# Full hand-synchronised Bass kernel for two pre-norm graph layers: prologue, Horner passes with fp16 hi/lo operands, interleaved layer-norm chain and semaphore schedule

A Trainium2 kernel in raw Bass, reviewed for correctness before it was run.

## The reference

~~~python
import numpy as np
import jax
import jax.numpy as jnp
def _softmax(x, axis=-1):
    return jax.nn.softmax(x, axis=axis)
def _gelu(x):
    return jax.nn.gelu(x, approximate=True)
def _silu(x):
    return jax.nn.silu(x)
def _sigmoid(x):
    return jax.nn.sigmoid(x)
def _layernorm(x, axis=-1, eps=1e-05):
    m = jnp.mean(x, axis=axis, keepdims=True)
    v = jnp.var(x, axis=axis, keepdims=True)
    return (x - m) / jnp.sqrt(v + eps)
def _scatter_add(tgt, idx, src, axis=0):
    return tgt.at[idx].add(src)
def _segment_sum(src, seg, n):
    return jax.ops.segment_sum(src, seg, n)
kernel_name = 'mk_adj_preln_d2_adj_r2_20bb8a'
def setup_inputs(seed: int=0):
    np.random.seed(seed)
    _w = jnp.asarray
    def _rec_inputs():
        import jax
        import jax.numpy as jnp
        _gk = jax.random.key(seed)
        x = -0.0002928 + 1 * jax.random.normal(jax.random.fold_in(_gk, 1), (8, 1024, 128), jnp.float32)
        _a = jax.random.bernoulli(jax.random.fold_in(_gk, 2), 0.00195312, (1024, 1024))
        _a = jnp.logical_or(_a, jnp.swapaxes(_a, -1, -2))
        _a = jnp.logical_or(_a, jnp.eye(1024, dtype=bool))
        _af = _a.astype(jnp.float32)
        _af = _af * jax.random.uniform(jax.random.fold_in(_gk, 3), (1024, 1024), jnp.float32, 0.05, 1)
        adj = _af
        return (x, adj)
    x, adj = _rec_inputs()
    def _L0_gnn_setup():
        import jax, jax.numpy as jnp
        import numpy as np
        B, N, F_IN, F_OUT, K = (16, 1024, 128, 128, 3)
        def _scaled_laplacian(adj):
            n = adj.shape[0]
            A = adj * (1.0 - jnp.eye(n, dtype=adj.dtype))
            deg = A.sum(axis=1)
            safe = jnp.where(deg > 0, deg, 1.0)
            dinv = jnp.where(deg > 0, 1.0 / jnp.sqrt(safe), 0.0)
            return -(dinv[:, None] * A * dinv[None, :])
        key = jax.random.key(seed)
        k1, k2, k3, _ = jax.random.split(key, 4)
        x = jax.random.normal(k1, (B, N, F_IN), dtype=jnp.float32)
        adj = jax.random.uniform(k2, (N, N), dtype=jnp.float32)
        Ws = jax.random.normal(k3, (K, F_IN, F_OUT), dtype=jnp.float32) / np.float32(np.sqrt(F_IN))
        bias = jnp.zeros((F_OUT,), dtype=jnp.float32)
        return {'x': x, 'adj': adj, 'Ws': Ws, 'bias': bias}
    _L0_gnn_all = _L0_gnn_setup()
    _L0_gnn_in = {k: v for k, v in _L0_gnn_all.items() if k in ('Ws', 'bias')}
    del _L0_gnn_all
    def _L1_gnn_setup():
        import jax, jax.numpy as jnp
        import numpy as np
        from jax import lax
        CONV_ORDER = 3
        def _chebyshev(adj, x, order):
            def step(carry, _):
                nxt = jnp.einsum('ij,bjc->bic', adj, carry)
                return (nxt, nxt)
            _, xs = lax.scan(step, x, None, length=order)
            return jnp.moveaxis(xs, 0, -1)
        key = jax.random.key(seed)
        k1, k2, k3, k4 = jax.random.split(key, 4)
        B, E, C_in, C_out, K, n_adjs = (8, 2048, 128, 128, CONV_ORDER, 2)
        x_1 = jax.random.normal(k1, (B, E, C_in), dtype=jnp.float32)
        adj0 = jax.random.normal(k2, (E, E), dtype=jnp.float32) / np.sqrt(E)
        adj1 = jax.random.normal(k3, (E, E), dtype=jnp.float32) / np.sqrt(E)
        kdim = K * n_adjs + 1
        std = 1.414 * np.sqrt(2.0 / float((C_in + C_out) * kdim))
        weight_1 = std * jax.random.normal(k4, (C_in, C_out, kdim), dtype=jnp.float32)
        return {'x_1': x_1, 'adj0': adj0, 'adj1': adj1, 'weight_1': weight_1}
    _L1_gnn_all = _L1_gnn_setup()
    _L1_gnn_in = {k: v for k, v in _L1_gnn_all.items() if k in ('weight_1',)}
    del _L1_gnn_all
    return {'x': x, 'adj': adj, 'L0_gnn_Ws': _L0_gnn_in['Ws'], 'L0_gnn_bias': _L0_gnn_in['bias'], 'L1_gnn_weight_1': _L1_gnn_in['weight_1']}
def reference(x, adj, L0_gnn_Ws, L0_gnn_bias, L1_gnn_weight_1):
    import jax
    import jax.numpy as jnp
    def _L0_gnn_ref(x, adj, Ws, bias):
        import jax, jax.numpy as jnp
        import numpy as np
        B, N, F_IN, F_OUT, K = (16, 1024, 128, 128, 3)
        def _scaled_laplacian(adj):
            n = adj.shape[0]
            A = adj * (1.0 - jnp.eye(n, dtype=adj.dtype))
            deg = A.sum(axis=1)
            safe = jnp.where(deg > 0, deg, 1.0)
            dinv = jnp.where(deg > 0, 1.0 / jnp.sqrt(safe), 0.0)
            return -(dinv[:, None] * A * dinv[None, :])
        L = _scaled_laplacian(adj)
        Tx0 = x
        out = jnp.einsum('bnf,fo->bno', Tx0, Ws[0])
        Tx1 = jnp.einsum('mn,bnf->bmf', L, Tx0)
        out = out + jnp.einsum('bnf,fo->bno', Tx1, Ws[1])
        for k in range(2, K):
            Tx2 = 2.0 * jnp.einsum('mn,bnf->bmf', L, Tx1) - Tx0
            out = out + jnp.einsum('bnf,fo->bno', Tx2, Ws[k])
            Tx0, Tx1 = (Tx1, Tx2)
        return out + bias
    def _L1_gnn_ref(x_1, adj0, adj1, weight_1):
        import jax, jax.numpy as jnp
        import numpy as np
        from jax import lax
        CONV_ORDER = 3
        def _chebyshev(adj, x, order):
            def step(carry, _):
                nxt = jnp.einsum('ij,bjc->bic', adj, carry)
                return (nxt, nxt)
            _, xs = lax.scan(step, x, None, length=order)
            return jnp.moveaxis(xs, 0, -1)
        parts = [x_1[..., None], _chebyshev(adj0, x_1, CONV_ORDER), _chebyshev(adj1, x_1, CONV_ORDER)]
        x_all = jnp.concatenate(parts, axis=3)
        y_1 = jnp.einsum('bnik,iok->bno', x_all, weight_1)
        return y_1
    h = jnp.maximum(_layernorm(x, axis=-1), 0.0)
    x = x + _L0_gnn_ref(h, adj, L0_gnn_Ws, L0_gnn_bias)
    h = jnp.maximum(_layernorm(x, axis=-1), 0.0)
    x = x + _L1_gnn_ref(h, adj, adj, L1_gnn_weight_1)
    return x
_drawn_inputs = setup_inputs
def setup_inputs(seed=0):
    import zlib
    import numpy as np
    out = dict(_drawn_inputs(seed))
    spreads = {'L0_gnn_bias': (0.0, 0.1)}
    factors = {}
    for name, (base, spread) in spreads.items():
        noise = np.random.default_rng([zlib.crc32(name.encode()), seed]).standard_normal(out[name].shape)
        drawn = base * np.exp(spread * noise) if base else spread * noise
        out[name] = jnp.asarray(drawn.astype(out[name].dtype))
    for name, factor in factors.items():
        out[name] = (out[name] * factor).astype(out[name].dtype)
    return out
~~~

## The kernel

A first version; none has passed the check yet.

The kernel computes both residual graph layers in one launch with G resident in SBUF. Each polynomial in the adjacency is evaluated by Horner's rule: two passes for the Laplacian layer and three for the second layer, whose two equal adjacencies let the weights be summed in advance. Every fp32 operand is scaled by a power of two and split into an fp16 high and low part, so that three fp16 matmuls replace one fp32 matmul. The layer-norm, transpose and weight chain of the next half or layer runs between adjacency products, and layer 1's weights are loaded and prepared late to shorten the prologue.

~~~python
from contextlib import ExitStack
import concourse.bass as bass
from concourse import mybir
F32 = mybir.dt.float32
F16 = mybir.dt.float16
I32 = mybir.dt.int32
ALU = mybir.AluOpType
ACT = mybir.ActivationFunctionType
AX = mybir.AxisListType
ABSMAX = bass.bass_isa.ReduceOp.absmax
P = 128
EXPONENT = 0x7F800000
TINY = 2.0 ** -100
PART = 2.0 ** 14
H_SCALE = 2.0 ** 11
EPS = 1e-5
def build(nc, x, adj, w0, bias, w1, out):
    B, N, F = x.shape
    M = N // P
    HB = B // 2
    HC = HB * F
    NB = [3, 4]
    PAIRS = M // 2
    DIAG = N + P
    J1 = 2 * M
    x_t = x.rearrange("b (m p) f -> m p b f", p=P)
    out_t = out.rearrange("b (m p) f -> m p b f", p=P)
    adj_t = adj.rearrange("(m p) n -> m p n", p=P)
    with ExitStack() as ctx:
        def sb(name, shape, dt=F32):
            return ctx.enter_context(nc.sbuf_tensor(name, shape, dt))
        def sem(name):
            return ctx.enter_context(nc.semaphore(name))
        G = sb("G", [P, 3, M, B * F])
        work = sb("work", [P, M * HC])
        stage = [work[:, u * N:(u + 1) * N] for u in range(2)]
        As = [work[:, (2 + u) * N:(3 + u) * N] for u in range(2)]
        G3 = work[:, :].rearrange("p (m n) -> p m n", m=M)
        Zh = sb("Zh", [P, 2, M, HC], F16)
        Zl = sb("Zl", [P, 2, M, HC], F16)
        ATh_all = sb("ATh", [P, M * DIAG], F16)
        ATl_all = sb("ATl", [P, M * DIAG], F16)
        ATh, ATl = (t[:, 0:M * N].rearrange("p (k m) -> p k m", k=M) for t in (ATh_all, ATl_all))
        ATh_diag, ATl_diag = (t[:, :].rearrange("p (k m) -> p k m", m=DIAG)[:, :, 0:P]
                              for t in (ATh_all, ATl_all))
        ADh = sb("ADh", [P, M, P], F16)
        ADl = sb("ADl", [P, M, P], F16)
        Dg = [sb(f"Dg{u}", [P, P]) for u in range(2)]
        xn = [sb(f"xn{u}", [P, HC]) for u in range(2)]
        hTh = [sb(f"hTh{u}", [P, HC], F16) for u in range(2)]
        hTl = [sb(f"hTl{u}", [P, HC], F16) for u in range(2)]
        w0_in = sb("w0_in", [P, 3, F])
        w1_in = sb("w1_in", [P, F, 7])
        wcat = [w0_in, sb("w1_cat", [P, 4, F])]
        Wh = [sb(f"Wh{i}", [P, NB[i] * F], F16) for i in range(2)]
        Wl = [sb(f"Wl{i}", [P, NB[i] * F], F16) for i in range(2)]
        ident = sb("ident", [P, P])
        offdiag = sb("offdiag", [P, P])
        bias_b = sb("bias_b", [P, F])
        junk = Zl[:, 1, 0:N // HC, :].rearrange("p m n -> p (m n)")
        bn6 = [sb(f"bn6_{u}", [P, HB, 6]) for u in range(2)]
        moments = [sb(f"moments{u}", [P, HB, 2]) for u in range(2)]
        var = [sb(f"var{u}", [P, HB]) for u in range(2)]
        sd = [sb(f"sd{u}", [P, HB]) for u in range(2)]
        r0 = [sb(f"r0_{u}", [P, HB]) for u in range(2)]
        nt = [sb(f"nt{u}", [P, HB]) for u in range(2)]
        rstd = [sb(f"rstd{u}", [P, HB]) for u in range(2)]
        wmax = sb("wmax", [P, 2])
        wgmax = sb("wgmax", [P, 2])
        wscale = sb("wscale", [P, 2])
        wback = sb("wback", [P, 2])
        amax = [sb(f"amax{u}", [P, 1]) for u in range(2)]
        ascale = [sb(f"ascale{u}", [P, 1]) for u in range(2)]
        aback = sb("aback", [P, 2, M])
        rowsum = sb("rowsum", [P, M])
        dvec = sb("dvec", [P, 2, M])
        dt = [sb(f"dt{i}", [P, M]) for i in range(8)]
        tmax = sb("tmax", [P, 2, M])
        dmax = sb("dmax", [P, 2, M])
        hmax = sb("hmax", [P, 2])
        hgmax = sb("hgmax", [P, 2])
        zscale = sb("zscale", [P, 2, M])
        zback = sb("zback", [P, 2])
        alpha = sb("alpha", [P, 2, M])
        pw = sb("pw", [P, 24, 3])
        psA = ctx.enter_context(nc.psum_tensor("psA", [P, 2, 512], F32))
        psT = ctx.enter_context(nc.psum_tensor("psT", [P, 2, 512], F32))
        psW = ctx.enter_context(nc.psum_tensor("psW", [P, HB, 512], F32))
        adj_in = [sem(f"adj_in{u}") for u in range(2)]
        x_in = [sem(f"x_in{u}") for u in range(2)]
        (w_in0, w_in1, bias_in, out_done, consts, w_combined, w_max, w_gmax, w_scale, w_hi, w_lo,
         pow2_step, a_max, a_scale, as_scaled, dg_copied, as_ready, a_sum, at_transposed, at_hi,
         at_done, dinv_step, ln_stats, ln_moments, ln_var, ln_sd, ln_r0, ln_n1, ln_n2, ln_n3,
         ln_rstd, xn_done, xT_done, hT_hi, hT_lo, hw_done, gcols_done, g0_done, bias_added,
         col_max, mm_done, bank_free, hm_step, half_max, half_gmax, scale_ready, z_hi, z_lo,
         diag_hi, diag_lo) = (sem(n) for n in (
            "w_in0 w_in1 bias_in out_done consts w_combined w_max w_gmax w_scale w_hi w_lo "
            "pow2_step a_max a_scale as_scaled dg_copied as_ready a_sum at_transposed at_hi "
            "at_done dinv_step ln_stats ln_moments ln_var ln_sd ln_r0 ln_n1 ln_n2 ln_n3 "
            "ln_rstd xn_done xT_done hT_hi hT_lo hw_done gcols_done g0_done bias_added "
            "col_max mm_done bank_free hm_step half_max half_gmax scale_ready z_hi z_lo "
            "diag_hi diag_lo").split())
        def tile(j, c, m):
            return G[:, j, m, c * HC:(c + 1) * HC]
        def by_batch(ap):
            return ap.rearrange("p (b f) -> p b f", f=F)
        def last_of_chain(layer, c, m):
            return tile(2, c, m) if layer == 0 else G3[:, m, :]
        SOURCE = [lambda c, m: last_of_chain(0, c, m), lambda c, m: tile(1, c, m),
                  lambda c, m: last_of_chain(1, c, m), lambda c, m: tile(2, c, m), lambda c, m: tile(1, c, m)]
        TARGET = [1, 0, 2, 1, 0]
        LAYER = [0, 0, 1, 1, 1]
        block = ctx.enter_context(nc.Block())
        @block.sync
        def _(sp):
            sp.dma_start(w0_in[:, :, :], w0.rearrange("k i o -> i k o")).then_inc(w_in0, 16)
            sp.dma_start(bias_b[:, :], bias.partition_broadcast(P)).then_inc(bias_in, 16)
            with sp.Fori(0, PAIRS) as i:
                for u in range(2):
                    m = 2 * i + u
                    sp.wait_ge(x_in[u], 16 * i)
                    sp.dma_start(by_batch(tile(0, 0, m)), x_t[m, :, 0:HB, :]).then_inc(x_in[u], 16)
                    sp.wait_ge(as_scaled, m + 1)
                    sp.dma_start(stage[u], adj_t[m, :, :]).then_inc(adj_in[u], 16)
            with sp.Fori(0, PAIRS) as i:
                for u in range(2):
                    sp.wait_ge(x_in[u], 16 * i + 16 * PAIRS)
                    sp.dma_start(by_batch(tile(0, 1, 2 * i + u)), x_t[2 * i + u, :, HB:B, :]).then_inc(x_in[u], 16)
            sp.dma_start(w1_in[:, :, :], w1).then_inc(w_in1, 16)
            for c in range(2):
                with sp.Fori(0, M) as m:
                    sp.wait_ge(bank_free, m + (8 + c) * M + 3)
                    sp.dma_start(out_t[m, :, c * HB:(c + 1) * HB, :], by_batch(tile(0, c, m))).then_inc(out_done, 16)
            sp.wait_ge(out_done, 16 * 2 * M)
        @block.gpsimd
        def _(pool):
            nc.gpsimd.memset(ident[:, :], 0.0).then_inc(consts, 1)
            nc.gpsimd.memset(offdiag[:, :], 1.0).then_inc(consts, 1)
            pool.wait_ge(consts, 2)
            for t, v in ((ident, 1.0), (offdiag, 0.0)):
                nc.gpsimd.affine_select(out=t[:, :], in_=t[:, :], compare_op=ALU.not_equal, fill=v, base=0,
                                        pattern=[[-1, P]], channel_multiplier=1).then_inc(consts, 1)
            pool.wait_ge(consts, 4)
            pool.wait_ge(w_max, 1)
            nc.gpsimd.partition_all_reduce(wgmax[:, 0:1], wmax[:, 0:1], P, ABSMAX).then_inc(w_gmax, 1)
            def add_bias(j, c, m):
                pool.wait_ge(xn_done, j + 1)
                nc.gpsimd.tensor_tensor(by_batch(tile(0, c, m)), by_batch(tile(0, c, m)), bias_b[:, :].unsqueeze(1).broadcast_to([P, HB, F]),
                                        ALU.add).then_inc(bias_added, 1)
            nc.gpsimd.memset(wgmax[:, 1:2], 0.0).then_inc(as_scaled, 2)
            pool.wait_ge(bias_in, 16)
            with pool.Fori(0, PAIRS) as i:
                for u in range(2):
                    m = 2 * i + u
                    pool.wait_ge(a_scale, m + 1)
                    pool.wait_ge(at_done, m + 1)
                    nc.gpsimd.tensor_scalar(As[u], stage[u], ascale[u][:, :], None, ALU.mult).then_inc(as_scaled, 1)
                    pool.wait_ge(as_scaled, m + 3)
                    own = As[u][:, bass.ts(m, P)]
                    nc.gpsimd.tensor_copy(Dg[u][:, :], own).then_inc(dg_copied, 1)
                    pool.wait_ge(dg_copied, m + 1)
                    nc.gpsimd.tensor_tensor(own, own, offdiag[:, :], ALU.mult).then_inc(as_ready, 1)
                    add_bias(m, 0, m)
            def reduce_half(q):
                pool.wait_ge(half_max, q + 1)
                c = q % 2
                nc.gpsimd.partition_all_reduce(hgmax[:, c:c + 1], hmax[:, c:c + 1], P, ABSMAX).then_inc(half_gmax, 1)
            reduce_half(0)
            with pool.Fori(0, M) as m:
                add_bias(m + M, 1, m)
            reduce_half(1)
            pool.wait_ge(w_max, 2)
            nc.gpsimd.partition_all_reduce(wgmax[:, 1:2], wmax[:, 1:2], P, ABSMAX).then_inc(w_gmax, 1)
            for q in range(2, 10):
                reduce_half(q)
        @block.scalar
        def _(act):
            def chain_sd(j, u):
                act.wait_ge(ln_var, j + 1)
                nc.scalar.activation(sd[u][:, :], var[u][:, :], ACT.Sqrt).then_inc(ln_sd, 1)
            def chain_hi(j, u):
                act.wait_ge(xT_done, j + 1)
                nc.scalar.activation(hTh[u][:, :], psT[:, 0, :], ACT.Relu).then_inc(hT_hi, 1)
            def chain_columns(j, layer, c, m):
                act.wait_ge(hw_done, j + 1)
                if layer == 1:
                    nc.scalar.activation(by_batch(G3[:, m, :]), psW[:, :, 3 * F:4 * F], ACT.Copy,
                                         scale=wback[:, 1:2])
                for k in (1, 2):
                    last = nc.scalar.activation(by_batch(tile(k, c, m)), psW[:, :, k * F:(k + 1) * F], ACT.Copy,
                                                scale=wback[:, layer:layer + 1])
                last.then_inc(gcols_done, 1)
            def weights_hi(layer):
                act.wait_ge(w_scale, layer + 1)
                nc.scalar.activation(Wh[layer][:, :], wcat[layer][:, :, :].rearrange("p k o -> p (k o)"), ACT.Copy,
                                     scale=wscale[:, layer:layer + 1]).then_inc(w_hi, 1)
            def split_hi(q):
                c = q % 2
                act.wait_ge(scale_ready, q + 1)
                with act.Fori(0, M) as m:
                    nc.scalar.activation(Zh[:, c, m, :], SOURCE[q // 2](c, m), ACT.Copy,
                                         scale=zscale[:, c, bass.ds(m, 1)]).then_inc(z_hi, 1)
            weights_hi(0)
            with act.Fori(0, PAIRS) as i:
                for u in range(2):
                    m = 2 * i + u
                    chain_sd(m, u)
                    act.wait_ge(as_ready, m + 1)
                    nc.scalar.activation(junk, As[u], ACT.Copy,
                                         accum_out=rowsum[:, bass.ds(m, 1)]).then_inc(a_sum, 1)
                    chain_hi(m, u)
                    act.wait_ge(at_transposed, m + 1)
                    nc.scalar.activation(ATh[:, :, bass.ts(m, P)], psA[:, :, :].rearrange("p a (k m) -> p (a k) m", m=P),
                                         ACT.Copy)
                    nc.scalar.activation(ADh[:, m, :], psT[:, 1, 0:P], ACT.Copy).then_inc(at_hi, 1)
                    chain_columns(m, 0, 0, m)
            act.wait_ge(dinv_step, 3)
            nc.scalar.activation(dt[3][:, :], dt[2][:, :], ACT.Sqrt).then_inc(dinv_step, 1)
            split_hi(0)
            with act.Fori(0, PAIRS) as i:
                for u in range(2):
                    j = 2 * i + u + M
                    chain_sd(j, u)
                    chain_hi(j, u)
                    chain_columns(j, 0, 1, 2 * i + u)
            split_hi(1)
            weights_hi(1)
            split_hi(2)
            split_hi(3)
            def follow(c, m, u, j):
                chain_hi(j, 1 - u)
                chain_sd(j + 1, u)
                chain_columns(j, 1, c, m)
            chain_sd(J1, 0)
            for c in range(2):
                if c == 1:
                    chain_hi(J1 + M - 1, 1)
                    chain_sd(J1 + M, 0)
                    chain_columns(J1 + M - 1, 1, 0, M - 1)
                    split_hi(4)
                with act.Fori(0, PAIRS - 1) as i:
                    for u in (1, 0):
                        m = 2 * i + (1 if u else 2)
                        follow(c, m - 1, u, m - 1 + J1 + c * M)
                follow(c, M - 2, 1, M - 2 + J1 + c * M)
            act.wait_ge(mm_done, 4 * M)
            nc.scalar.copy(ATh_diag, ADh[:, :, :]).then_inc(diag_hi, 1)
            chain_hi(J1 + 2 * M - 1, 1)
            chain_columns(J1 + 2 * M - 1, 1, 1, M - 1)
            for q in range(5, 10):
                split_hi(q)
        @block.tensor
        def _(pe):
            def products(q, m, bank, ks):
                c = q % 2
                for k in ks:
                    for a, z in ((ATh, Zh), (ATh, Zl), (ATl, Zh)):
                        last = nc.tensor.matmul(psA[:, bank, :], a[:, k, bass.ts(m, P)], z[:, c, k, :],
                                                start=(k == 0 and z is Zh and a is ATh),
                                                stop=(k == M - 1 and a is ATl))
                if ks[-1] == M - 1:
                    last.then_inc(mm_done, 1)
            def chain_transpose(j, u):
                pe.wait_ge(xn_done, j + 1)
                pe.wait_ge(hT_lo, j)
                for b in range(HB):
                    last = nc.tensor.transpose(psT[:, 0, b * F:(b + 1) * F], xn[u][:, b * F:(b + 1) * F], ident[:, :])
                last.then_inc(xT_done, 1)
            def chain_weights(j, u, layer):
                pe.wait_ge(hT_lo, j + 1)
                pe.wait_ge(g0_done, j)
                n = NB[layer] * F
                for b in range(HB):
                    for h, w in ((hTh, Wh), (hTh, Wl), (hTl, Wh)):
                        last = nc.tensor.matmul(psW[:, b, 0:n], h[u][:, b * F:(b + 1) * F], w[layer][:, :],
                                                start=(h is hTh and w is Wh), stop=(h is hTl))
                last.then_inc(hw_done, 1)
            def slot(q, m, bank, g, chain=()):
                pe.wait_ge(bank_free, g + 1)
                steps = [s for j, u, layer in chain for s in ((chain_transpose, (j, u)), (chain_weights, (j, u, layer)))]
                parts = max(len(steps), 1)
                for n in range(parts):
                    products(q, m, bank, list(range(n * M // parts, (n + 1) * M // parts)))
                    if steps:
                        steps[n][0](*steps[n][1])
            def half_ready(q):
                pe.wait_ge(z_lo, M * (q + 1))
            pe.wait_ge(consts, 4)
            pe.wait_ge(w_lo, 1)
            with pe.Fori(0, PAIRS) as i:
                for u in range(2):
                    m = 2 * i + u
                    chain_transpose(m, u)
                    pe.wait_ge(as_ready, m + 1)
                    pe.wait_ge(at_done, m + 2)
                    for k in range(M):
                        nc.tensor.transpose(psA[:, k // 4, (k % 4) * P:(k % 4 + 1) * P],
                                            As[u][:, k * P:(k + 1) * P], ident[:, :])
                    nc.tensor.transpose(psT[:, 1, 0:P], Dg[u][:, :], ident[:, :]).then_inc(at_transposed, 1)
                    chain_weights(m, u, 0)
            pe.wait_ge(at_done, M + 2)
            half_ready(0)
            with pe.Fori(0, PAIRS // 2) as i:
                for u in range(2):
                    m = 2 * i + u
                    slot(0, m, u, m, [(2 * m + M, 0, 0), (2 * m + M + 1, 1, 0)])
            with pe.Fori(0, PAIRS // 2) as i:
                for u in range(2):
                    m = 2 * i + u + M // 2
                    slot(0, m, u, m)
            half_ready(1)
            with pe.Fori(0, PAIRS) as i:
                for u in range(2):
                    slot(1, 2 * i + u, u, 2 * i + u + M)
            pe.wait_ge(w_lo, 2)
            for c in range(2):
                half_ready(2 + c)
                g0 = (2 + c) * M
                slot(2 + c, 0, 0, g0, [(J1 + M - 1, 1, 1)] if c else [])
                with pe.Fori(0, PAIRS - 1) as i:
                    for u in (1, 0):
                        m = 2 * i + (1 if u else 2)
                        slot(2 + c, m, u, m + g0, [(m - 1 + J1 + c * M, 1 - u, 1)])
                slot(2 + c, M - 1, 1, g0 + M - 1, [(M - 2 + J1 + c * M, 0, 1)])
            pe.wait_ge(diag_hi, 1)
            pe.wait_ge(diag_lo, 1)
            half_ready(4)
            slot(4, 0, 0, 4 * M, [(J1 + 2 * M - 1, 1, 1)])
            with pe.Fori(0, PAIRS - 1) as i:
                for u in (1, 0):
                    m = 2 * i + (1 if u else 2)
                    slot(4, m, u, m + 4 * M)
            slot(4, M - 1, 1, 5 * M - 1)
            for q in range(5, 10):
                half_ready(q)
                with pe.Fori(0, PAIRS) as i:
                    for u in range(2):
                        slot(q, 2 * i + u, u, 2 * i + u + q * M)
        @block.vector
        def _(dve):
            def power_of_two(src, n, call):
                t = pw[:, n, :]
                nc.vector.tensor_scalar(t[:, 0:1], src, TINY, None, ALU.max).then_inc(pow2_step, 1)
                dve.wait_ge(pow2_step, 3 * call + 1)
                nc.vector.tensor_scalar(t[:, 1:2].bitcast(I32), t[:, 0:1].bitcast(I32), EXPONENT, None,
                                        ALU.bitwise_and).then_inc(pow2_step, 1)
                dve.wait_ge(pow2_step, 3 * call + 2)
                nc.vector.reciprocal(t[:, 2:3], t[:, 1:2]).then_inc(pow2_step, 1)
                dve.wait_ge(pow2_step, 3 * call + 3)
                return t[:, 1:2], t[:, 2:3]
            def weights(layer):
                cat = wcat[layer][:, :, :].rearrange("p k o -> p (k o)")
                dve.wait_ge(w_combined, 2 * layer + 2)
                nc.vector.tensor_reduce(wmax[:, layer:layer + 1], cat, AX.X, ALU.max,
                                        apply_absolute_value=True).then_inc(w_max, 1)
                dve.wait_ge(w_gmax, layer + 1)
                p, rp = power_of_two(wgmax[:, layer:layer + 1], layer, layer)
                nc.vector.tensor_scalar(wback[:, layer:layer + 1], p, 1.0 / (PART * H_SCALE), None, ALU.mult)
                nc.vector.tensor_scalar(wscale[:, layer:layer + 1], rp, PART, None, ALU.mult).then_inc(w_scale, 1)
                dve.wait_ge(w_scale, layer + 1)
                dve.wait_ge(w_hi, layer + 1)
                nc.vector.scalar_tensor_tensor(Wl[layer][:, :], cat, wscale[:, layer:layer + 1], Wh[layer][:, :],
                                               ALU.mult, ALU.subtract).then_inc(w_lo, 1)
            def normalise(j, u, c, m):
                src = tile(0, c, m)
                for b in range(HB):
                    last = nc.vector.bn_stats(bn6[u][:, b, :], src[:, b * F:(b + 1) * F])
                last.then_inc(ln_stats, 1)
                dve.wait_ge(ln_stats, j + 1)
                dve.nop(nofuse=True)
                for b in range(HB):
                    last = nc.vector.bn_aggr(moments[u][:, b, :], bn6[u][:, b, :])
                last.then_inc(ln_moments, 1)
                dve.wait_ge(ln_moments, j + 1)
                nc.vector.tensor_scalar(var[u][:, :], moments[u][:, :, 1], EPS, None, ALU.add).then_inc(ln_var, 1)
                dve.wait_ge(ln_sd, j + 1)
                nc.vector.reciprocal(r0[u][:, :], sd[u][:, :]).then_inc(ln_r0, 1)
                dve.wait_ge(ln_r0, j + 1)
                nc.vector.tensor_tensor(nt[u][:, :], r0[u][:, :], var[u][:, :], ALU.mult).then_inc(ln_n1, 1)
                dve.wait_ge(ln_n1, j + 1)
                nc.vector.tensor_tensor(nt[u][:, :], nt[u][:, :], r0[u][:, :], ALU.mult).then_inc(ln_n2, 1)
                dve.wait_ge(ln_n2, j + 1)
                nc.vector.tensor_scalar(nt[u][:, :], nt[u][:, :], -0.5 * H_SCALE, 1.5 * H_SCALE, ALU.mult,
                                        ALU.add).then_inc(ln_n3, 1)
                dve.wait_ge(ln_n3, j + 1)
                nc.vector.tensor_tensor(rstd[u][:, :], nt[u][:, :], r0[u][:, :], ALU.mult).then_inc(ln_rstd, 1)
                dve.wait_ge(ln_rstd, j + 1)
                for b in range(HB):
                    last = nc.vector.tensor_scalar(xn[u][:, b * F:(b + 1) * F], src[:, b * F:(b + 1) * F],
                                                   moments[u][:, b, 0:1], rstd[u][:, b:b + 1],
                                                   ALU.subtract, ALU.mult)
                last.then_inc(xn_done, 1)
            def chain_lo(j, u):
                dve.wait_ge(hT_hi, j + 1)
                nc.vector.scalar_tensor_tensor(hTl[u][:, :], psT[:, 0, :], 0.0, hTh[u][:, :],
                                               ALU.max, ALU.subtract).then_inc(hT_lo, 1)
            def chain_first(j, layer, c, m):
                dve.wait_ge(gcols_done, j + 1)
                if layer == 0:
                    dve.wait_ge(bias_added, j + 1)
                nc.vector.scalar_tensor_tensor(by_batch(tile(0, c, m)), psW[:, :, 0:F], wback[:, layer:layer + 1],
                                               by_batch(tile(0, c, m)), ALU.mult, ALU.add).then_inc(g0_done, 1)
                nc.vector.tensor_reduce(tmax[:, c, bass.ds(m, 1)], last_of_chain(layer, c, m), AX.X, ALU.max,
                                        apply_absolute_value=True).then_inc(col_max, 1)
            def evacuate(q, m, bank, g):
                p, c = q // 2, q % 2
                t = tile(TARGET[p], c, m)
                dve.wait_ge(mm_done, g + 1)
                nc.vector.scalar_tensor_tensor(t, psA[:, bank, :], alpha[:, c, bass.ds(m, 1)], t,
                                               ALU.mult, ALU.add).then_inc(bank_free, 1)
                if p in (0, 2, 3):
                    dve.wait_ge(bank_free, g + 3)
                    nc.vector.tensor_reduce(tmax[:, c, bass.ds(m, 1)], t, AX.X, ALU.max,
                                            apply_absolute_value=True).then_inc(col_max, 1)
            MAXIMA = [M, 5 * M // 2, 3 * M, 4 * M, 5 * M, 6 * M + 1, 7 * M, 8 * M, 9 * M, 10 * M]
            def split_lo(q):
                c, layer = q % 2, LAYER[q // 2]
                dve.wait_ge(col_max, MAXIMA[q])
                nc.vector.tensor_tensor(dmax[:, c, :], tmax[:, c, :], dvec[:, layer, :], ALU.mult).then_inc(hm_step, 1)
                dve.wait_ge(hm_step, 2 * q + 1)
                nc.vector.tensor_reduce(hmax[:, c:c + 1], dmax[:, c, :], AX.X, ALU.max,
                                        apply_absolute_value=True).then_inc(half_max, 1)
                dve.wait_ge(half_gmax, q + 1)
                pq, rp = power_of_two(hgmax[:, c:c + 1], 2 + M + q, 2 + M + q)
                nc.vector.tensor_scalar(zback[:, c:c + 1], pq, 1.0 / PART, None, ALU.mult).then_inc(hm_step, 1)
                nc.vector.tensor_scalar(zscale[:, c, :], dvec[:, layer, :], rp, PART, ALU.mult,
                                        ALU.mult).then_inc(scale_ready, 1)
                dve.wait_ge(hm_step, 2 * q + 2)
                nc.vector.tensor_scalar(alpha[:, c, :], aback[:, layer, :], zback[:, c:c + 1], None, ALU.mult)
                dve.wait_ge(scale_ready, q + 1)
                with dve.Fori(0, M) as m:
                    dve.wait_ge(z_hi, m + M * q + 1)
                    nc.vector.scalar_tensor_tensor(Zl[:, c, m, :], SOURCE[q // 2](c, m), zscale[:, c, bass.ds(m, 1)],
                                                   Zh[:, c, m, :], ALU.mult, ALU.subtract).then_inc(z_lo, 1)
            nc.vector.memset(dvec[:, 1, :], 1.0).then_inc(bank_free, 2)
            nc.vector.memset(tmax[:, :, :], 0.0).then_inc(at_done, 2)
            dve.wait_ge(w_in0, 16)
            nc.vector.tensor_tensor(w0_in[:, 0, :], w0_in[:, 0, :], w0_in[:, 2, :], ALU.subtract).then_inc(w_combined, 1)
            nc.vector.tensor_scalar(w0_in[:, 2, :], w0_in[:, 2, :], 2.0, None, ALU.mult).then_inc(w_combined, 1)
            weights(0)
            with dve.Fori(0, PAIRS) as i:
                for u in range(2):
                    m = 2 * i + u
                    dve.wait_ge(x_in[u], 16 * i + 16)
                    normalise(m, u, 0, m)
                    dve.wait_ge(adj_in[u], 16 * i + 16)
                    nc.vector.tensor_reduce(amax[u][:, :], stage[u], AX.X, ALU.max,
                                            apply_absolute_value=True).then_inc(a_max, 1)
                    dve.wait_ge(a_max, m + 1)
                    p, rp = power_of_two(amax[u][:, :], 2 + u, m + 2)
                    nc.vector.tensor_scalar(aback[:, 1, bass.ds(m, 1)], p, 1.0 / PART, None, ALU.mult)
                    nc.vector.tensor_scalar(ascale[u][:, :], rp, PART, None, ALU.mult).then_inc(a_scale, 1)
                    chain_lo(m, u)
                    dve.wait_ge(at_hi, m + 1)
                    nc.vector.tensor_tensor(ATl[:, :, bass.ts(m, P)], psA[:, :, :].rearrange("p a (k m) -> p (a k) m", m=P),
                                            ATh[:, :, bass.ts(m, P)], ALU.subtract)
                    nc.vector.tensor_tensor(ADl[:, m, :], psT[:, 1, 0:P], ADh[:, m, :], ALU.subtract).then_inc(at_done, 1)
                    chain_first(m, 0, 0, m)
            dve.wait_ge(a_sum, M)
            nc.vector.tensor_tensor(dt[0][:, :], rowsum[:, :], aback[:, 1, :], ALU.mult).then_inc(dinv_step, 1)
            dve.wait_ge(dinv_step, 1)
            nc.vector.tensor_scalar(dt[1][:, :], dt[0][:, :], 0.0, None, ALU.is_gt).then_inc(dinv_step, 1)
            dve.wait_ge(dinv_step, 2)
            nc.vector.tensor_scalar(dt[4][:, :], dt[1][:, :], -1.0, 1.0, ALU.mult, ALU.add).then_inc(hm_step, 1)
            nc.vector.tensor_tensor(dt[5][:, :], dt[0][:, :], dt[1][:, :], ALU.mult).then_inc(hm_step, 1)
            dve.wait_ge(hm_step, 2)
            nc.vector.tensor_tensor(dt[2][:, :], dt[5][:, :], dt[4][:, :], ALU.add).then_inc(dinv_step, 1)
            dve.wait_ge(dinv_step, 4)
            nc.vector.reciprocal(dt[6][:, :], dt[3][:, :]).then_inc(dinv_step, 1)
            dve.wait_ge(dinv_step, 5)
            nc.vector.tensor_tensor(dt[7][:, :], dt[6][:, :], dt[2][:, :], ALU.mult).then_inc(dinv_step, 1)
            dve.wait_ge(dinv_step, 6)
            nc.vector.tensor_tensor(dt[7][:, :], dt[7][:, :], dt[6][:, :], ALU.mult).then_inc(dinv_step, 1)
            dve.wait_ge(dinv_step, 7)
            nc.vector.tensor_scalar(dt[7][:, :], dt[7][:, :], -0.5, 1.5, ALU.mult, ALU.add).then_inc(dinv_step, 1)
            dve.wait_ge(dinv_step, 8)
            nc.vector.tensor_tensor(dt[7][:, :], dt[7][:, :], dt[6][:, :], ALU.mult).then_inc(dinv_step, 1)
            dve.wait_ge(dinv_step, 9)
            nc.vector.tensor_tensor(dvec[:, 0, :], dt[7][:, :], dt[1][:, :], ALU.mult).then_inc(dinv_step, 1)
            dve.wait_ge(dinv_step, 10)
            nc.vector.tensor_tensor(dt[0][:, :], dvec[:, 0, :], aback[:, 1, :], ALU.mult).then_inc(dinv_step, 1)
            dve.wait_ge(dinv_step, 11)
            nc.vector.tensor_scalar(aback[:, 0, :], dt[0][:, :], -1.0, None, ALU.mult).then_inc(dinv_step, 1)
            dve.wait_ge(dinv_step, 12)
            split_lo(0)
            with dve.Fori(0, PAIRS // 2) as i:
                for u in range(2):
                    m = 2 * i + u
                    for v in range(2):
                        j = 2 * m + v + M
                        dve.wait_ge(x_in[v], 16 * m + 16 * PAIRS + 16)
                        normalise(j, v, 1, 2 * m + v)
                        chain_lo(j, v)
                        chain_first(j, 0, 1, 2 * m + v)
                    evacuate(0, m, u, m)
            split_lo(1)
            dve.wait_ge(w_in1, 16)
            nc.vector.tensor_copy(wcat[1][:, 0, :], w1_in[:, :, 0]).then_inc(w_combined, 1)
            nc.vector.tensor_tensor(wcat[1][:, 1:4, :], w1_in[:, :, 1:4].rearrange("p o k -> p k o"),
                                    w1_in[:, :, 4:7].rearrange("p o k -> p k o"), ALU.add).then_inc(w_combined, 1)
            with dve.Fori(0, PAIRS // 2) as i:
                for u in range(2):
                    m = 2 * i + u + M // 2
                    evacuate(0, m, u, m)
            split_lo(2)
            weights(1)
            with dve.Fori(0, PAIRS) as i:
                for u in range(2):
                    evacuate(1, 2 * i + u, u, 2 * i + u + M)
            split_lo(3)
            def follow(c, m, u, g, j):
                chain_lo(j, 1 - u)
                evacuate(2 + c, m, u, g)
                dve.wait_ge(bank_free, g + 3)
                normalise(j + 1, u, c, m)
                chain_first(j, 1, c, m - 1)
            for c in range(2):
                g0 = (2 + c) * M
                if c == 0:
                    evacuate(2, 0, 0, g0)
                    dve.wait_ge(bank_free, g0 + 3)
                    normalise(J1, 0, 0, 0)
                else:
                    chain_lo(J1 + M - 1, 1)
                    evacuate(3, 0, 0, g0)
                    dve.wait_ge(bank_free, g0 + 3)
                    normalise(J1 + M, 0, 1, 0)
                    chain_first(J1 + M - 1, 1, 0, M - 1)
                    split_lo(4)
                with dve.Fori(0, PAIRS - 1) as i:
                    for u in (1, 0):
                        m = 2 * i + (1 if u else 2)
                        follow(c, m, u, m + g0, m - 1 + J1 + c * M)
                follow(c, M - 1, 1, g0 + M - 1, M - 2 + J1 + c * M)
            nc.vector.tensor_copy(ATl_diag, ADl[:, :, :]).then_inc(diag_lo, 1)
            chain_lo(J1 + 2 * M - 1, 1)
            evacuate(4, 0, 0, 4 * M)
            chain_first(J1 + 2 * M - 1, 1, 1, M - 1)
            split_lo(5)
            with dve.Fori(0, PAIRS - 1) as i:
                for u in (1, 0):
                    m = 2 * i + (1 if u else 2)
                    evacuate(4, m, u, m + 4 * M)
            evacuate(4, M - 1, 1, 5 * M - 1)
            split_lo(6)
            for q in range(5, 10):
                with dve.Fori(0, PAIRS) as i:
                    for u in range(2):
                        evacuate(q, 2 * i + u, u, 2 * i + u + q * M)
                if q + 2 < 10:
                    split_lo(q + 2)
_INS = ["x", "adj", "L0_gnn_Ws", "L0_gnn_bias", "L1_gnn_weight_1"]
def kernel(**inputs):
    import numpy as _np
    import concourse.bacc as _bacc
    from concourse import mybir as _mybir
    from concourse.bass_utils import run_bass_kernel_spmd as _run
    nc = _bacc.Bacc("TRN2", target_bir_lowering=False, num_devices=1)
    arrays, args = {}, []
    for name in _INS:
        a = _np.ascontiguousarray(inputs[name])
        arrays[f"in_{name}_dram"] = a
        args.append(nc.dram_tensor(f"in_{name}_dram", a.shape, _mybir.dt.from_np(a.dtype), kind="ExternalInput").ap())
    shape = arrays["in_x_dram"].shape
    args.append(nc.dram_tensor("out_0_dram", shape, _mybir.dt.float32, kind="ExternalOutput").ap())
    build(nc, *args)
    r = _run(nc, [arrays], core_ids=[0])
    return r.results[0]["out_0_dram"]
~~~

## The check

The check is the build for the chip, then a run in the instruction-level simulator with its race detector on. The run must end, and the outputs must be finite and agree with the reference within bounds. The ways it can end:

A. it passes
B. a data race: two accesses to the same memory (SBUF, PSUM or DRAM) that nothing orders, a PSUM bank conflict among them
C. a semaphore race: a wait that different increments can meet, or an increment or clear that is not ordered with a wait and can change what the wait sees
D. deadlock or hang: instructions wait on each other for ever, whether the build finds the cycle, the simulator stops, or the run times out
E. NaN or inf turns up in an output or on the way
F. wrong values: finite, but they differ from the reference by more than the check allows
G. a read of memory that was never written or still holds another tile's data, or an access out of bounds
H. the build refuses the kernel: no space, an operand or instruction that the hardware rules do not allow, or a check of the builder such as low-precision accumulation
I. the chip stops the program with an error

## The review, before the run

**Capacity.** G takes 96 KiB, `work` 16, Zh and Zl 32, the two AT buffers 36. With everything else the total is about 211,800 bytes per partition. The Trainium skill's SBUF page gives about 208 KiB (212,992 bytes) usable, so it fits narrowly. PSUM is 2 + 2 + 4 banks, exactly 8.

**Algebra.** `w0_in[:,0] - w0_in[:,2]`, `W1` and `2*W2` are the right Horner coefficients. Layer 1 sums w[k] and w[k+3]. `ATh_diag` lands at k*1152 = k*N + k*P, the diagonal blocks. Safe.

**Ranges.** A and Z stay below 2^15 and h below about 11.4 * 2^11 = 23,347, all inside fp16. `TINY` guards the reciprocal. Safe.

**Loads.** `as_scaled` starts at 2, so the first two adjacency loads pass. Later ones wait for the `stage` reader. Each `x_in[u]` load waits for the previous one on that semaphore. Safe.

**PSUM.**
- psA in the prologue: PE waits `at_done, m + 2`, with an initial 2. Safe.
- psT bank 0: PE waits `hT_lo, j`, and DVE reads only after `hT_hi`. Safe.
- psW: DVE follows `gcols_done`, and PE waits `g0_done, j`. Safe.
- Passes: `bank_free` starts at 2. PE waits g + 1 and the evacuation's reader waits g + 3. Safe.
- `MAXIMA[1]` = 8 + 4*3 = 20 = 5M/2. Safe.

**`pow2_step`, the least trusted place.** `power_of_two` adds three increments per call and waits for `3 * call + 1`, `+ 2` and `+ 3`. The argument `call` must therefore equal the number of calls already made on DVE. No other instruction increments this semaphore.

The order in the DVE stream is as follows:
- `weights(0)` passes `layer` = 0. It waits for 1, 2, 3 and leaves the count at 3.
- The prologue loop comes next with `power_of_two(amax[u][:, :], 2 + u, m + 2)`. At m = 0 that is call 2, although only one call has been made.
- Its first instruction raises the count to 4, and the next line waits for 3*2 + 1 = 7.

Label 1 belongs to `weights(1)`, which stands after `split_lo(2)`, far below the loop. The numbering would fit if both weight calls came before the loop. DVE is waiting for increments that only its own later instructions can make, so the wait can never be met.

The stall then spreads:
- `a_scale` stays 0, so Pool stops at `pool.wait_ge(a_scale, m + 1)`.
- `as_ready` stays 0, so ACT stops before `junk` and PE stops before the adjacency transposes.
- SP stops at `as_scaled, 3` for m = 2.

All five engines are blocked and the run cannot end.

**Before the stall.** The constants, weights 0 and one `normalise` have run. `consts`, `w_combined`, `w_max`, `w_gmax`, `w_scale`, `w_hi`, `w_lo` and the `ln_*` chain at j = 0 each order their producer and consumer. `wgmax[:, 1:2]` is disjoint from the column DVE reads. No race or unwritten read appears in that stretch.

**Behind the stall.** Two further counts are off:
- `weights(1)` would wait for 4 to 6 on a semaphore already far past that, so its waits would order nothing.
- `hm_step` gets two increments in the dinv code (`dt[4]`, `dt[5]`), yet `split_lo` waits for `2 * q + 1` and `2 * q + 2`, two too low. The read of `dmax` right after its write would be unordered. The skill's VectorE page says the pipeline drain does not make a same-engine read-after-write safe. That would be a race, but it is never reached.

**Build risk.** fp16 matmuls with N ≤ 512, at most one PSUM tensor input per DVE instruction, no Pool access to PSUM and fp32 transposes are all legal. The narrow SBUF margin and the dynamic index expressions leave a small chance of refusal.

A 1%, B 2%, C 3%, D 86%, E 1%, F 1%, G 1%, H 4%, I 1%.

Forecast: D.

## The result

The version deadlocked.

~~~text
DeadlockException: Deadlock detected!
simulate(): machine quiescent with 6 timeline(s) still parked — deadlock:
  core 0 I-224: parked on SemWait { wait: SyncWait { sync_type: semaphore, id: 117, ant_name: Some("a_scale"), wait_mode: sem_ge_reg, wait_value: None, wait_reg: Some("Pool_tmp_221") }, receive_overhead_ns: 8 }
  core 0 I-3667: parked on SemWait { wait: SyncWait { sync_type: semaphore, id: 115, ant_name: Some("pow2_step"), wait_mode: sem_ge_reg, wait_value: None, wait_reg: Some("DVE_tmp_3664") }, receive_overhead_ns: 7 }
  core 0 I-3669: parked on DeviceAcquire { device: Engine { engine: DVE, component: WAIT_STAGE }, role: OTHER, parts: DeviceParts { mask: 65535, mode: 0 } }
  core 0 I-5665: parked on SemWait { wait: SyncWait { sync_type: semaphore, id: 118, ant_name: Some("as_scaled"), wait_mode: sem_ge_reg, wait_value: None, wait_reg: Some("SP_tmp_75") }, receive_overhead_ns: 0 }
  core 0 I-5685: parked on SemWait { wait: SyncWait { sync_type: semaphore, id: 120, ant_name: Some("as_ready"), wait_mode: sem_ge_reg, wait_value: None, wait_reg: Some("Activation_tmp_329") }, receive_overhead_ns: 4 }
  core 0 I-955: parked on SemWait { wait: SyncWait { sync_type: semaphore, id: 120, ant_name: Some("as_ready"), wait_mode: sem_ge_reg, wait_value: None, wait_reg: Some("PE_tmp_945") }, receive_overhead_ns: 12 }
  Core 0: DVE waits for an instruction of its own.
  The program has branches, so an instruction said to be still to come may never run.
  Core 0: DVE is stuck at I-3667 (TensorScalarPtr, kernel.py:345): pow2_step (Sem115) is 4 and must be >= 7. DVE I-3659 (TensorScalarPtr, kernel.py:343) adds 1 on each pass of its loop, and DVE is stuck in that loop at I-3667; 38 more instructions would add to it.
  Core 0: ACT is stuck at I-5685 (FusedRegOps, just before kernel.py:209): as_ready (Sem120) is 0 and must be >= 1. PL I-239 (TensorTensor, kernel.py:162) would add 1, but comes 5 instructions after I-224, where PL is stuck; 1 more instruction would add to it.
  Core 0: SP is stuck at I-5665 (FusedRegOps, just before kernel.py:124): as_scaled (Sem118) is 2 and must be >= 3. PL I-225 (TensorScalarPtr, kernel.py:157) would add 1, but comes 1 instruction after I-224, where PL is stuck; 1 more instruction would add to it.
  Core 0: PL is stuck at I-224 (EventSemaphore, just before kernel.py:157): a_scale (Sem117) is 0 and must be >= 1. DVE I-3682 (TensorScalarPtr, kernel.py:452) would add 1, but comes 6 instructions after I-3667, where DVE is stuck; 1 more instruction would add to it.
[cut]
~~~

## The repair

A later version passed the same check. Against the failing version:

~~~diff
--- before.py
+++ after.py
@@ -82,7 +82,7 @@
         zscale = sb("zscale", [P, 2, M])
         zback = sb("zback", [P, 2])
         alpha = sb("alpha", [P, 2, M])
-        pw = sb("pw", [P, 24, 3])
+        pw = sb("pw", [P, 14, 3])
         psA = ctx.enter_context(nc.psum_tensor("psA", [P, 2, 512], F32))
         psT = ctx.enter_context(nc.psum_tensor("psT", [P, 2, 512], F32))
         psW = ctx.enter_context(nc.psum_tensor("psW", [P, HB, 512], F32))
@@ -90,13 +90,13 @@
         x_in = [sem(f"x_in{u}") for u in range(2)]
         (w_in0, w_in1, bias_in, out_done, consts, w_combined, w_max, w_gmax, w_scale, w_hi, w_lo,
          pow2_step, a_max, a_scale, as_scaled, dg_copied, as_ready, a_sum, at_transposed, at_hi,
-         at_done, dinv_step, ln_stats, ln_moments, ln_var, ln_sd, ln_r0, ln_n1, ln_n2, ln_n3,
+         at_done, dinv_step, deg_parts, ln_stats, ln_moments, ln_var, ln_sd, ln_r0, ln_n1, ln_n2, ln_n3,
          ln_rstd, xn_done, xT_done, hT_hi, hT_lo, hw_done, gcols_done, g0_done, bias_added,
          col_max, mm_done, bank_free, hm_step, half_max, half_gmax, scale_ready, z_hi, z_lo,
          diag_hi, diag_lo) = (sem(n) for n in (
             "w_in0 w_in1 bias_in out_done consts w_combined w_max w_gmax w_scale w_hi w_lo "
             "pow2_step a_max a_scale as_scaled dg_copied as_ready a_sum at_transposed at_hi "
-            "at_done dinv_step ln_stats ln_moments ln_var ln_sd ln_r0 ln_n1 ln_n2 ln_n3 "
+            "at_done dinv_step deg_parts ln_stats ln_moments ln_var ln_sd ln_r0 ln_n1 ln_n2 ln_n3 "
             "ln_rstd xn_done xT_done hT_hi hT_lo hw_done gcols_done g0_done bias_added "
             "col_max mm_done bank_free hm_step half_max half_gmax scale_ready z_hi z_lo "
             "diag_hi diag_lo").split())
@@ -145,6 +145,7 @@
             nc.gpsimd.partition_all_reduce(wgmax[:, 0:1], wmax[:, 0:1], P, ABSMAX).then_inc(w_gmax, 1)
             def add_bias(j, c, m):
                 pool.wait_ge(xn_done, j + 1)
+                pool.nop(nofuse=True)
                 nc.gpsimd.tensor_tensor(by_batch(tile(0, c, m)), by_batch(tile(0, c, m)), bias_b[:, :].unsqueeze(1).broadcast_to([P, HB, F]),
                                         ALU.add).then_inc(bias_added, 1)
             nc.gpsimd.memset(wgmax[:, 1:2], 0.0).then_inc(as_scaled, 2)
@@ -154,11 +155,13 @@
                     m = 2 * i + u
                     pool.wait_ge(a_scale, m + 1)
                     pool.wait_ge(at_done, m + 1)
+                    pool.nop(nofuse=True)
                     nc.gpsimd.tensor_scalar(As[u], stage[u], ascale[u][:, :], None, ALU.mult).then_inc(as_scaled, 1)
                     pool.wait_ge(as_scaled, m + 3)
                     own = As[u][:, bass.ts(m, P)]
                     nc.gpsimd.tensor_copy(Dg[u][:, :], own).then_inc(dg_copied, 1)
                     pool.wait_ge(dg_copied, m + 1)
+                    pool.nop(nofuse=True)
                     nc.gpsimd.tensor_tensor(own, own, offdiag[:, :], ALU.mult).then_inc(as_ready, 1)
                     add_bias(m, 0, m)
             def reduce_half(q):
@@ -354,7 +357,7 @@
                 nc.vector.tensor_reduce(wmax[:, layer:layer + 1], cat, AX.X, ALU.max,
                                         apply_absolute_value=True).then_inc(w_max, 1)
                 dve.wait_ge(w_gmax, layer + 1)
-                p, rp = power_of_two(wgmax[:, layer:layer + 1], layer, layer)
+                p, rp = power_of_two(wgmax[:, layer:layer + 1], layer, layer * (M + 3))
                 nc.vector.tensor_scalar(wback[:, layer:layer + 1], p, 1.0 / (PART * H_SCALE), None, ALU.mult)
                 nc.vector.tensor_scalar(wscale[:, layer:layer + 1], rp, PART, None, ALU.mult).then_inc(w_scale, 1)
                 dve.wait_ge(w_scale, layer + 1)
@@ -363,6 +366,7 @@
                                                ALU.mult, ALU.subtract).then_inc(w_lo, 1)
             def normalise(j, u, c, m):
                 src = tile(0, c, m)
+                dve.nop(nofuse=True)
                 for b in range(HB):
                     last = nc.vector.bn_stats(bn6[u][:, b, :], src[:, b * F:(b + 1) * F])
                 last.then_inc(ln_stats, 1)
@@ -421,7 +425,7 @@
                 nc.vector.tensor_reduce(hmax[:, c:c + 1], dmax[:, c, :], AX.X, ALU.max,
                                         apply_absolute_value=True).then_inc(half_max, 1)
                 dve.wait_ge(half_gmax, q + 1)
-                pq, rp = power_of_two(hgmax[:, c:c + 1], 2 + M + q, 2 + M + q)
+                pq, rp = power_of_two(hgmax[:, c:c + 1], 4 + q, M + 1 + q + (q > 1))
                 nc.vector.tensor_scalar(zback[:, c:c + 1], pq, 1.0 / PART, None, ALU.mult).then_inc(hm_step, 1)
                 nc.vector.tensor_scalar(zscale[:, c, :], dvec[:, layer, :], rp, PART, ALU.mult,
                                         ALU.mult).then_inc(scale_ready, 1)
@@ -447,7 +451,7 @@
                     nc.vector.tensor_reduce(amax[u][:, :], stage[u], AX.X, ALU.max,
                                             apply_absolute_value=True).then_inc(a_max, 1)
                     dve.wait_ge(a_max, m + 1)
-                    p, rp = power_of_two(amax[u][:, :], 2 + u, m + 2)
+                    p, rp = power_of_two(amax[u][:, :], 2 + u, m + 1)
                     nc.vector.tensor_scalar(aback[:, 1, bass.ds(m, 1)], p, 1.0 / PART, None, ALU.mult)
                     nc.vector.tensor_scalar(ascale[u][:, :], rp, PART, None, ALU.mult).then_inc(a_scale, 1)
                     chain_lo(m, u)
@@ -461,9 +465,9 @@
             dve.wait_ge(dinv_step, 1)
             nc.vector.tensor_scalar(dt[1][:, :], dt[0][:, :], 0.0, None, ALU.is_gt).then_inc(dinv_step, 1)
             dve.wait_ge(dinv_step, 2)
-            nc.vector.tensor_scalar(dt[4][:, :], dt[1][:, :], -1.0, 1.0, ALU.mult, ALU.add).then_inc(hm_step, 1)
-            nc.vector.tensor_tensor(dt[5][:, :], dt[0][:, :], dt[1][:, :], ALU.mult).then_inc(hm_step, 1)
-            dve.wait_ge(hm_step, 2)
+            nc.vector.tensor_scalar(dt[4][:, :], dt[1][:, :], -1.0, 1.0, ALU.mult, ALU.add).then_inc(deg_parts, 1)
+            nc.vector.tensor_tensor(dt[5][:, :], dt[0][:, :], dt[1][:, :], ALU.mult).then_inc(deg_parts, 1)
+            dve.wait_ge(deg_parts, 2)
             nc.vector.tensor_tensor(dt[2][:, :], dt[5][:, :], dt[4][:, :], ALU.add).then_inc(dinv_step, 1)
             dve.wait_ge(dinv_step, 4)
             nc.vector.reciprocal(dt[6][:, :], dt[3][:, :]).then_inc(dinv_step, 1)
@@ -498,12 +502,12 @@
             nc.vector.tensor_copy(wcat[1][:, 0, :], w1_in[:, :, 0]).then_inc(w_combined, 1)
             nc.vector.tensor_tensor(wcat[1][:, 1:4, :], w1_in[:, :, 1:4].rearrange("p o k -> p k o"),
                                     w1_in[:, :, 4:7].rearrange("p o k -> p k o"), ALU.add).then_inc(w_combined, 1)
+            weights(1)
             with dve.Fori(0, PAIRS // 2) as i:
                 for u in range(2):
                     m = 2 * i + u + M // 2
                     evacuate(0, m, u, m)
             split_lo(2)
-            weights(1)
             with dve.Fori(0, PAIRS) as i:
                 for u in range(2):
                     evacuate(1, 2 * i + u, u, 2 * i + u + M)
~~~

## Which parts matter

Each of these was run through the same check:

- the repair without its part at lines 157 to 162 (from `nc.gpsimd.tensor_scalar(As[u], stage[u], ascale[u][:, :], None, ALU.mu`) of the failing version: passed the check
- only the part of the repair at lines 85 to 93 (from `pw = sb("pw", [P, 24, 3])`) of the failing version: was refused by the build ("ValueError: not enough values to unpack (expected 51, got 50) /   line 566, in kernel: build(nc, *args) /   line 91, in build: (w_in0, w_in1, bias_in, out_done, consts, w_combined, w_max, w_gmax, w_scale, w_hi, w_lo,")
- only the part of the repair at lines 99 to 148 (from `"at_done dinv_step ln_stats ln_moments ln_var ln_sd ln_r0 ln_n1 ln_n2 `) of the failing version: was refused by the build ("ValueError: too many values to unpack (expected 50) /   line 567, in kernel: build(nc, *args) /   line 91, in build: (w_in0, w_in1, bias_in, out_done, consts, w_combined, w_max, w_gmax, w_scale, w_hi, w_lo,")
- only the part of the repair at lines 424 to 450 (from `pq, rp = power_of_two(hgmax[:, c:c + 1], 2 + M + q, 2 + M + q)`) of the failing version: failed with a data race ("RaceCondition: Single-core race (core 0) / READ(dmax) without proper synchronization with prior op WRITE(dmax) which is DVE instruction #257, but this READ is only synchronized with DVE instructions through #256. / Prior Instruction I-3851 : DVE TensorTensor wait:S[col_max]>=8 out=[dt.float32@dmax_set:[[16, 128], [1, 8]]] in=[dt.float32@tmax_set:[[16, 128], [1, 8]], dt.float32@dvec_set:[[16, 128], [1, 8]]] op=AluOpType.mult  update:S[hm_step]++1")
- the repair without its part at lines 99 to 148 (from `"at_done dinv_step ln_stats ln_moments ln_var ln_sd ln_r0 ln_n1 ln_n2 `) of the failing version: was refused by the build ("ValueError: not enough values to unpack (expected 51, got 50) /   line 569, in kernel: build(nc, *args) /   line 91, in build: (w_in0, w_in1, bias_in, out_done, consts, w_combined, w_max, w_gmax, w_scale, w_hi, w_lo,")
- the repair without its part at lines 357 to 366 (from `p, rp = power_of_two(wgmax[:, layer:layer + 1], layer, layer)`) of the failing version: failed with a data race ("RaceCondition: Single-core race (core 0) / READ(pw) without proper synchronization with prior op WRITE(pw) which is DVE instruction #468, but this READ is only synchronized with DVE instructions through #467. / Prior Instruction I-4322 : DVE TensorScalarPtr wait:S[w_gmax]>=2 out=[dt.float32@pw_set+3:[[42, 128], [1, 1]]] in=[dt.float32@wgmax_set+1:[[2, 128], [1, 1]], 0.0000000000000000000000000000007888609052210118] op0=AluOpType.max reverse0=False op1=AluOpType.bypass reverse1=False apply_transpose=False is_tensor_scalar_addr=False is_scalar_tensor_tenso")

## Why

**The fault.** `power_of_two` adds three increments to `pow2_step` and waits for `3 * call + 1`, `+ 2` and `+ 3`. The argument `call` must therefore equal the number of calls already made on DVE. In the prologue loop the call is `power_of_two(amax[u][:, :], 2 + u, m + 2)`. Before it, DVE has made only the call in `weights(0)`.

`weights(0)` leaves the count at 3. At m = 0 the first instruction of the helper (line 343) raises it to 4. The next wait, carried at line 345, asks for 3 * 2 + 1 = 7. This is the message: "pow2_step (Sem115) is 4 and must be >= 7".

The next increments of `pow2_step` stand in DVE's own stream at or after that wait, so DVE waits for itself. The other engines follow:
- Pool waits before line 157 for `a_scale`, which DVE raises at line 452, after its stuck wait.
- ACT and PE wait for `as_ready`, which Pool raises at line 162, after its stuck wait.
- SP waits for `as_scaled` >= 3, and the count is 2. Pool would raise it at line 157.

**The same numbering further on.** The old labels (0, 1, 2 to 9, 10 to 19) fit a stream with both weight calls first. In the code `weights(1)` comes after `split_lo(2)`. So `split_lo(0)` to `split_lo(2)` carry 10, 11, 12 where 9, 10, 11 calls precede them. Correcting only the loop would leave `split_lo(0)` with a count of 28, waiting for 31 (not run; the `dmax` race described below stands earlier in `split_lo(0)`, so the check would meet that first).

**A second cycle by reading (not run).** In code order, DVE reaches `dve.wait_ge(half_gmax, q + 1)` in `split_lo(2)` before `weights(1)`. Pool reaches `pool.wait_ge(w_max, 2)` before `reduce_half(2)`, and only `weights(1)` makes `w_max` 2. ACT likewise puts `weights_hi(1)` before `split_hi(2)`. The order on DVE disagrees with both.

**What the repair does.**
- `m + 1` in the loop removes the printed deadlock, and `M + 1 + q + (q > 1)` corrects the labels of `split_lo(0)` and `split_lo(1)`. With these two lines alone the run went on to a race on `dmax`.
- That race is a separate fault. The dinv code raised `hm_step` by 2, so `split_lo(0)` found its wait for 1 already met. The semaphore `deg_parts` takes those two increments away. The lines naming it must change together; the part with either name line, run without the other, was refused for an unpack count.
- `layer * (M + 3)` gives `weights(1)` label 11. Without that part the run raced on `pw`, because a wait for 4 to 6 was long satisfied. The part also holds the nop in `normalise`, but the race message names `pw`.
- Moving `weights(1)` before `split_lo(2)` makes label 11 of `weights(1)` and label 12 of `split_lo(2)` true; labels 13 to 19 fit either place. It also removes the second cycle.

These lines cure the counts; they do not hide them. After them the sequence is 0, 1 to 8, 9, 10, 11, 12 to 19, matching the code order.

**What has nothing to do with it.** The two nops at lines 157 to 162 are not needed to pass this check: the repair passed without them. `pw` with 14 rows and the row index `4 + q` only save space (by reading).

**Not settled.** No run takes out the nop in `add_bias` or the nop in `normalise` alone, so whether either is needed is open. No run leaves `weights(1)` in its old place with the other repairs.

## On a chip

Yes. DVE would wait for increments that only its own later instructions make, so the kernel would hang on a chip too; this rests on the code, and the Trainium skill's page on debugging hangs names unsatisfiable semaphore waits as a cause of hangs. With the hang cured, the two hidden races could give stale reads, since, as the review notes, the pipeline drain does not order a read after a write on the same engine.

## The review in hindsight

The forecast and the cause were right. The deciding step was counting real calls against labels: "At m = 0 that is call 2, although only one call has been made." The predicted 4 against 7, and the stops of Pool, ACT, PE and SP, match the tool message. Both hidden counts it named, `hm_step` and `weights(1)`, appeared as races in the partial runs.

The real flaw is in the part behind the stall. "Two further counts are off" stopped too early. `split_lo(q)` with `2 + M + q` gives 10, 11, 12 for the first three calls, against 9, 10, 11 calls made, so it is off as well.

"`weights(1)` would wait for 4 to 6 on a semaphore already far past that" assumes, without a check against the other engines, that DVE gets there. Pool's `pool.wait_ge(w_max, 2)` stands before `reduce_half(2)`, while DVE's `split_lo(2)` waits for that reduction before `weights(1)`. Setting the DVE, Pool and ACT orders side by side would have shown this cycle.

## What to carry to other kernels

When a helper waits on absolute counts taken from a call index, list its calls in the engine's program order and compare each label with the number of calls already made, especially after one call has been moved. A wait for too high a count can hang, as here; a wait for too low a count passes early and can give a race, as the two partial runs show. Also check that no other code increments the same semaphore, and that the moved step keeps the same place relative to its partners on the other engines.
